# A change to a kernel

A Trainium2 kernel in raw Bass. Each change is traced through the code before it is run; then its result is given, and at the end why.

## The inputs

From the reference program:

~~~python
kernel_name = 'mk_xattn_seq_d4_seqx_r4_0c6d8c'
~~~

The reference program's inputs, by name, type and shape:

~~~text
x: float32 [2, 1024, 256]
ctx_1024: float32 [2, 77, 256]
mask_1xS2_bf0: bool [1, 77]
L0_xattn_norm1_scale: float32 [256]
L0_xattn_norm2_scale: float32 [256]
L0_xattn_Wq: float32 [256, 256]
L0_xattn_bq: float32 [256]
L0_xattn_Wk: float32 [256, 256]
L0_xattn_bk: float32 [256]
L0_xattn_Wv: float32 [256, 256]
L0_xattn_bv: float32 [256]
L0_xattn_Wz: float32 [256, 256]
L0_xattn_bz: float32 [256]
L0_xattn_Wgz: float32 [256, 256]
L0_xattn_bgz: float32 [256]
L0_xattn_Wgh: float32 [256, 256]
L0_xattn_bgh: float32 [256]
L0_xattn_Wg1: float32 [256, 64]
L0_xattn_bg1: float32 [64]
L0_xattn_Wg2: float32 [64, 256]
L0_xattn_bg2: float32 [256]
L0_xattn_Wgc1: float32 [256, 64]
L0_xattn_bgc1: float32 [64]
L0_xattn_Wgc2: float32 [64, 256]
L0_xattn_bgc2: float32 [256]
L0_xattn_Awq: float32 [256, 256]
L0_xattn_abq: float32 [256]
L0_xattn_Awk: float32 [256, 256]
L0_xattn_abk: float32 [256]
L0_xattn_Awv: float32 [256, 256]
L0_xattn_abv: float32 [256]
L0_xattn_Awo: float32 [256, 256]
L0_xattn_abo: float32 [256]
L0_xattn_Wf1: float32 [256, 1024]
L0_xattn_bf1: float32 [1024]
L0_xattn_Wf2: float32 [1024, 256]
L0_xattn_bf2: float32 [256]
L1_xattn_norm1_w: float32 [256]
L1_xattn_norm1_b: float32 [256]
L1_xattn_norm2_w: float32 [256]
L1_xattn_norm2_b: float32 [256]
L1_xattn_norm3_w: float32 [256]
L1_xattn_norm3_b: float32 [256]
L1_xattn_gamma1: float32 [256]
L1_xattn_gamma2: float32 [256]
L1_xattn_fc1_w: float32 [4, 256]
L1_xattn_fc1_b: float32 [4]
L1_xattn_fc2_w: float32 [256, 4]
L1_xattn_fc2_b: float32 [256]
L2_xattn_Wq: float32 [256, 256]
L2_xattn_bq: float32 [256]
L2_xattn_Wk: float32 [256, 256]
L2_xattn_bk: float32 [256]
L2_xattn_Wv: float32 [256, 256]
L2_xattn_bv: float32 [256]
L2_xattn_Wo: float32 [256, 256]
L2_xattn_ln_gamma: float32 [256]
L2_xattn_ln_beta: float32 [256]
L3_xattn_m_norm_w: float32 [256]
L3_xattn_in_proj_w: float32 [256, 1288]
L3_xattn_conv_w: float32 [768, 4]
L3_xattn_conv_b: float32 [768]
L3_xattn_dt_bias: float32 [8]
L3_xattn_A_log: float32 [8]
L3_xattn_D_skip: float32 [8]
L3_xattn_gnorm_w: float32 [512]
L3_xattn_out_proj_w: float32 [512, 256]
L3_xattn_ca_ln_w: float32 [256]
L3_xattn_ca_ln_b: float32 [256]
L3_xattn_Wq: float32 [256, 256]
L3_xattn_Wk: float32 [256, 256]
L3_xattn_Wv: float32 [256, 256]
L3_xattn_Wo: float32 [256, 256]
~~~

## The kernel

This version passes the check below. Parts that the changes do not touch are left out, as marked.

~~~python
from contextlib import ExitStack
import numpy as np
import concourse.bass as bass
from concourse import mybir
F32 = mybir.dt.float32
BF16 = mybir.dt.bfloat16
I32 = mybir.dt.int32
U8 = mybir.dt.uint8
ALU = mybir.AluOpType
ACT = mybir.ActivationFunctionType
AX = mybir.AxisListType
P = 128
B, S, D, M = 2, 1024, 256, 77
DC = D // P
T = 512
J = S // T
# ... lines 17 to 27 left out
    vec, at = {}, 0
# ... lines 29 to 93 left out
def xattn_stack_kernel(nc, xT, ctxT, mask, maskc, vecs, m0, m1, m2, rows6, consts, outT):
    vcol, nvec, mats, sizes = layout()
    with ExitStack() as ctx:
# ... lines 97 to 141 left out
        before, home = {}, {}
# ... lines 143 to 154 left out
        def sem(name):
            name = home.get(name, name)
            if name not in sems:
                sems[name] = ctx.enter_context(nc.semaphore(name))
            return sems[name]
        def after(name, n):
            return sem(name), n + before.get(name, 0)
        X = sb("X", [P, DC, B, S])
# ... lines 163 to 170 left out
        VS = sb("VS", [M, 2, B, D])
# ... lines 172 to 177 left out
        ps = ctx.enter_context(nc.psum_tensor("ps", [P, 8, 512], F32))
        def cn(name, rows=P):
            return CN[0:rows, CONST[name][0]:CONST[name][1]]
        def v(name, k=0):
            return VC[:, vcol[name][0] + k:vcol[name][0] + k + 1]
        def w(name, chunks):
            which, lo, hi = mats[name]
            return (WA, WA, WB)[which][:, lo:hi].rearrange("p (c n) -> p c n", c=chunks)
# ... lines 186 to 200 left out
        H = c1.take(DC, B, J, T + 1)
# ... lines 202 to 210 left out
        WGB = KB[:, 0:DC * D // 2].bitcast(BF16).rearrange(
# ... lines 212 to 222 left out
        UNITS = range(B * J)
# ... lines 224 to 230 left out
        QS = [c3.take(DC, T) for _ in range(B)]
        PX = [c3.take(8 * T + 256) for _ in range(B)]
        PT = [a[:, 0:6 * T].rearrange("p (k t) -> p k t", k=6) for a in PX]
        ST = [c3.take(DC, T) for _ in range(B)]
# ... lines 235 to 239 left out
        XC = [c3.take(DC, T) for _ in range(B)]
        RTB = [c3.take(T) for _ in range(B)]
        XCM = [XC, [c3.take(DC, T) for _ in range(B)]]
        FH = [[QS[b][:, k, :] if k < 2 else PT[b][:, k - 2, :] for k in range(8)] for b in range(B)]
        KEPT = sb("KEPT", [P, DC * B * M + 2 * D + 2 * P + B * 32])
        NXS = KEPT[:, 0:DC * B * M].rearrange("p (c n) -> p c n", c=DC)
        ECA, ECB = (KEPT[:, DC * B * M + k * D:DC * B * M + (k + 1) * D] for k in range(2))
        G6, GS = (KEPT[:, DC * B * M + 2 * D + k * P:DC * B * M + 2 * D + (k + 1) * P] for k in range(2))
# ... lines 248 to 260 left out
        U5 = c4r.take(T)
        WU = c4r.take(T)
# ... lines 263 to 265 left out
        USR = c4r.take(B, S)
        YSR = c4r.take(B, S)
# ... lines 268 to 270 left out
        XE = [PX[1][:, mo * 4 * T:(mo + 1) * 4 * T] for mo in range(DC)]
        O6 = [QS[n // 2][:, n % 2, :] for n in range(2 * B)]
        RD = [XC[n // 2][:, n % 2, :] for n in range(2 * B)]
        TILES = {0: ((0, 2, 0), (2, 3, 2), (3, 5, 0), (5, 6, 2), (6, 8, 0)),
# ... lines 275 to 281 left out
        XC1, SQ1 = XC + QS, ST + [PT[b][:, 0:2] for b in range(B)]
        RT1 = RTB + [PT[b][:, 2] for b in range(B)]
# ... lines 284 to 287 left out
        XB = [a.rearrange("p (c n) -> p c n", c=XBC) for a in xb]
        CV = [c7.take(XBC, T) for _ in range(B)]
# ... lines 290 to 293 left out
        STATE = [c7.take(DI) for _ in range(B)]
# ... lines 295 to 306 left out
        SQA = [xb[b][:, 0:DC * T].rearrange("p (c t) -> p c t", c=DC) for b in range(B)]
# ... lines 308 to 313 left out
        XT, WX, SE, YT = ([xb[b][:, k:k + 512] for b in range(B)] for k in (1024, 1536, 2048, 2560))
        LAM, ETR, DTR, LR = (ef[0][:, k * T:(k + 1) * T] for k in range(4))
        WR, RR = (ef[1][:, k * T:(k + 1) * T] for k in range(2))
        WM, EEN = (VB[:, k * T:(k + 1) * T].rearrange("p (s n) -> p s n", s=SUB) for k in range(2))
        free = sizes[1]
        SQL = [WA[:, free + b * DC * T:free + (b + 1) * DC * T].rearrange("p (c t) -> p c t", c=DC) for b in range(B)]
        RTL = [WA[:, free + (B * DC + b) * T:free + (B * DC + b + 1) * T] for b in range(B)]
        assert free + (B * DC + B) * T <= sizes[0]
        XL = [KB[:, b * DC * T:(b + 1) * DC * T].rearrange("p (c t) -> p c t", c=DC) for b in range(B)]
# ... lines 323 to 333 left out
        class Chain:
# ... lines 335 to 337 left out
            def link(self, ins):
                self.n += 1
                ins.then_inc(self.sem, 1)
                self.eng.wait_ge(self.sem, self.j * self.PER + (self.base + self.n))
# ... lines 342 to 344 left out
            def turn(self):
                assert self.n < self.PER, self.n
                self.eng.sem_inc(self.sem, self.PER - self.n)
# ... lines 348 to 350 left out
        def mm(out, lhsT, rhs, first=True, last=True):
            return nc.tensor.matmul(out, lhsT, rhs, start=first, stop=last)
# ... lines 353 to 367 left out
        def bank1(q, k):
            return ps[:, 2 * q + k, :]
        def part_of(q):
            return q % B, slice(q // B * T, (q // B + 1) * T)
        def rows(q):
            return slice(32 * q, 32 * q + 32)
        BS = range(B)
        MLP = ((0, 1, "square", 2, 3, 4, 5, 6, 7), (0, 1, "mean", 2, "square", 3, 4, "scores", 5, "turned", 6, 7))
# ... lines 376 to 380 left out
        NORMS = {"r1": 0, "r2": B * J, "l1": 2 * B * J, "x3": 3 * B * J, "r3": 4 * B * J, "l3": 4 * B * J + B}
        CENTRED = {"l1": 0, "x3": B * J, "l3": 2 * B * J}
        RT_OF = {"r1": RTR1, "r2": RTB, "l1": RT1, "x3": RTB, "l3": RTB}
        LAYER = {"a0": 0, "a2": 1, "a3": 2}
        SETS = {"a0": 0, "a2": 2 * B * J, "a3": 6 * B * J}
        CHUNKS = {"a0": 0, "a2": 4 * J, "a3": 8 * J}
        KEYS = {"a0": 0, "a2": 2, "a3": 6}
        PARTS = {"a0": 1, "a2": 2, "a3": 1}
        def norm_pe(pe, p, j, sq, mean, units=BS, at=bank, meanwhile=None):
            if mean:
                for b in units:
                    pe.wait_ge(*after("norm_sum", CENTRED[p] + n2(j, b)))
                    mm(at(b, 0), cn("mean"), sq[b][:, 0, :]).then_inc(sem("norm_mean"), 1)
            if meanwhile:
                meanwhile(0)
                meanwhile(1)
            for b in units:
                pe.wait_ge(*after("norm_sqs", NORMS[p] + n2(j, b)))
                mm(at(b, 1), cn("mean"), sq[b][:, 0, :]).then_inc(sem("norm_ms"), 1)
        def norm_act(act, p, j, src, sq, eps, mean, xc=None, units=BS, at=bank, table=True):
            for b in units:
                if mean:
                    act.wait_ge(*after("norm_xc", CENTRED[p] + n2(j, b)))
                nc.scalar.activation(sq[b][:, :, :], xc[b] if mean else src(b), ACT.Square).then_inc(sem("norm_sq"), 1)
            if table:
                nc.scalar.preload_act_table_set("natural_log_exp_and_others")
            for b in units:
                rt = RT_OF[p][b]
                act.wait_ge(*after("norm_ms", NORMS[p] + n2(j, b)))
# ... lines 410 to 416 stand in the diff
                for b in units:
                    dve.wait_ge(*after("norm_mean", CENTRED[p] + n2(j, b)))
                    nc.vector.tensor_tensor(xc[b], src(b), bc(at(b, 0), DC, 1), ALU.subtract).then_inc(sem("norm_xc"), 1)
            for b in units:
                dve.wait_ge(*after("norm_sq", NORMS[p] + n2(j, b)))
                nc.vector.tensor_tensor(sq[b][:, 0], sq[b][:, 0], sq[b][:, 1], ALU.add).then_inc(sem("norm_sqs"), 1)
            if between:
                between()
# ... lines 425 to 431 stand in the diff
                    last = mm(ps[:, K_BANK[p] + g, 0:B * M], feat(wk, c, g), CX[:, c, :], c == 0, c == DC - 1)
                last.then_inc(sem("kv_kp"), 1)
        def values_pe(pe, p, wv):
            for b in BS:
                for c in range(DC):
                    last = mm(ps[0:M, V_BANK[p], b * D:(b + 1) * D], CX[:, c, b * M:(b + 1) * M], wv[:, c, :], c == 0, c == DC - 1)
            last.then_inc(sem("kv_vp"), 1)
        def prep_act(act, p):
            act.wait_ge(*after("kv_vp", LAYER[p] + 1))
            if PARTS[p] == 1:
                nc.scalar.activation(VS[:, 0, :, :].rearrange("m b n -> m (b n)"), ps[0:M, V_BANK[p], :], ACT.Copy).then_inc(sem("kv_vs"), 1)
                return
            act.wait_ge(*after("vz", 1))
            for k in range(2):
                half = slice(16 * k, 16 * k + 16)
                ins = nc.scalar.activation(VS[:, k, :, :].rearrange("m b (h n) -> m (b h) n", n=32)[:, :, half],
                                           ps[0:M, V_BANK[p], :].rearrange("m (h n) -> m h n", n=32)[:, :, half], ACT.Copy)
            ins.then_inc(sem("kv_vs"), 1)
        def prep_dve(dve, p, bias):
            for g in range(2):
                keys = ps[:, K_BANK[p] + g, 0:B * M]
                dve.wait_ge(*after("kv_kp", 2 * LAYER[p] + g + 1))
                if p == "a3":
                    nc.vector.scalar_tensor_tensor(out=KF[:, 0, g, :, :], in0=keys.rearrange("p (b m) -> p b m", b=B), scalar=32 ** -0.5,
                                                   in1=bc(KEEP[:, :], B, 1), op0=ALU.mult, op1=ALU.mult).then_inc(sem("kv_kb"), 1)
                for k in range(PARTS[p]) if p != "a3" else ():
                    nc.vector.tensor_scalar(KF[:, k, g, :, :].rearrange("p b m -> p (b m)"), keys, v(bias, g),
                                            32 ** -0.5 if PARTS[p] == 1 else cn("half")[:, k:k + 1], ALU.add, ALU.mult).then_inc(sem("kv_kb"), 1)
# ... lines 460 to 465 left out
        def nunit(p, j, b):
            return LAYER[p] * B * J + n2(j, b)
        def attn_pe(pe, p, j, masked=False, qs=QS, ready=None, meanwhile=None):
            sets = key_sets(p)
            for i, (g, k) in enumerate(sets):
                for b in BS:
# ... lines 472 to 477 left out
                    for s in range(SUB):
                        for r in range(4):
                            row = slice(32 * r, 32 * r + 32)
# ... lines 481 to 487 left out
            for g in range(DC):
                for k in range(PARTS[p]):
# ... lines 490 to 492 left out
                    for b in BS:
# ... lines 494 to 499 left out
                        for r in range(4):
                            row = slice(32 * r, 32 * r + 32)
                            mm(bank(b, r)[0:M, :], KF[row, k, g, b, :], qs[b][row, g, :], True, False)
                        for r in range(4):
                            row = slice(32 * r, 32 * r + 32)
# ... lines 505 to 517 left out
        def attn_act(act, p, j, bias=0.0, table=True, meanwhile=None):
# ... lines 519 to 605 left out
            sp.dma_start(WB[:, :], m2).then_inc(sem("ld_w12"), 16)
# ... lines 607 to 659 left out
        def _(pe):
# ... lines 661 to 715 left out
            with pe.Fori(0, J) as j:
# ... lines 717 to 729 left out
                for b in BS:
                    pe.wait_ge(*after("gg", n2(j, b)))
                    for k, (lo, mo, to) in enumerate(((0, 0, 3), (0, 1, 1), (64, 0, 0), (64, 1, 2))):
                        if k == 2:
                            pe.wait_ge(*after("zg", nk(j, 4, 2 * b + 1)))
                        mm(bank(b, to), WA[lo:lo + 64, mats["Wg2c"][1] + mo * P:mats["Wg2c"][1] + (mo + 1) * P], GG[b][lo:lo + 64, :]).then_inc(sem("gam_mm"), 1)
# ... lines 736 to 749 left out
            def memory():
                pe.wait_ge(*after("ld_kv0", 16))
                keys_pe(pe, "a0", w("Awk", 2))
                values_pe(pe, "a0", w("Awv", 2))
                pe.wait_ge(*after("kv_kb", KEYS["a0"] + 2))
                pe.wait_ge(*after("kv_vs", LAYER["a0"] + 1))
# ... lines 756 to 779 left out
            pe.wait_ge(*after("kv_kb", KEYS["a0"] + 2))
            pe.wait_ge(*after("kv_vs", LAYER["a0"] + 1))
            def attention0(j):
                attn_pe(pe, "a0", j)
                for b in BS:
                    pe.wait_ge(*after("att_ctx", nchunk("a0", j, 1, b)))
                    for mo in range(DC):
                        for c in range(DC):
                            mm(bank(b, mo), feat(w("Awo", 2), c, mo), ST[b][:, c, :], c == 0, False)
                        for c in range(DC):
                            last = mm(bank(b, mo), feat(w("Wv", 2), c, mo), XN[:, c, b, tj(j)], False, c == DC - 1)
# ... lines 791 to 797 stand in the diff
                        last = mm(at[:, s * M:(s + 1) * M], X[:, c, b, t:t + P], NXS[:, c, b * M:(b + 1) * M], c == 0, c == DC - 1)
                last.then_inc(sem("b1_sc"), 1)
            def turned1(q, at):
                pe.wait_ge(*after("b1_pn", q + 1))
                for s in range(SUB):
                    last = nc.tensor.transpose(at[0:M, s * P:(s + 1) * P], PR[q % B][q // B][:, s, 0:M], cn("ident"))
                last.then_inc(sem("b1_tr"), 1)
            def mlp(j):
                items = MLP[j]
                for i in range(len(items) + 1):
                    for b in BS:
                        at = bank(b, i % 2)
                        if i >= 2 and i < len(items):
                            read = items[i - 2]
                            if read == "mean":
                                pe.wait_ge(*after("norm_xc", CENTRED["l1"] + b + 1))
                            elif read == "square":
                                pe.wait_ge(*after("norm_ln", (NORMS["l1"] if j else NORMS["r2"] + B) + b + 1))
# ... lines 816 to 821 left out
                        item = items[i] if i < len(items) else None
                        if item == "mean":
                            pe.wait_ge(*after("norm_sum", CENTRED["l1"] + b + 1))
                            mm(at, cn("mean"), SQ1[b][:, 0, :]).then_inc(sem("norm_mean"), 1)
                        elif item == "square":
                            pe.wait_ge(*after("norm_sqs", (NORMS["l1"] if j else NORMS["r2"] + B) + b + 1))
                            mm(at, cn("mean"), ST[b][:, 0, :]).then_inc(sem("norm_ms"), 1)
                        elif item == "scores":
                            scores1(b, at)
                        elif item == "turned":
                            turned1(b, at)
                        elif item is not None:
                            if item == 0:
                                pe.wait_ge(*after("norm_xn", NORMS["r2"] + n2(j, b)))
                                pe.wait_ge(*after("xr", n2(1, b)))
                            for c in range(DC):
                                last = mm(at, feat(w("Wf1", 2), c, item), XCM[j][b][:, c, :], c == 0, c == DC - 1)
# ... lines 839 to 846 left out
                            if k == 7:
                                last.then_inc(sem("f2_mm"), 1)
            attention0(0)
            queries(1)
            norm_pe(pe, "r2", 0, ST, False)
            for b in BS:
                pe.wait_ge(*after("norm_ln", NORMS["r2"] + b + 1))
                pe.wait_ge(*after("xr", n2(0, b)))
            attention0(1)
# ... lines 856 to 875 stand in the diff
            for mo in range(DC):
                for c in range(DC):
                    mm(ps[:, 3, mo:mo + 1], feat(w("Wq3", 2), c, mo), v("cab", c), c == 0, c == DC - 1)
# ... lines 879 to 902 stand in the diff
                    last = mm(ps[:, to + g, :], USR[rows(g), 0, t * P:(t + 1) * P], YSR[rows(g), 0, half * T:(half + 1) * T])
                last.then_inc(sem("p1"), 1)
            def maxima1(t):
                if t >= 2:
                    pe.wait_ge(*after("mn", t + 3))
                for half in range(2):
                    g = 2 * (t % 2) + half
                    last = mm(ps[:, 4 + g, :], USR[rows(g), 1, t * P:(t + 1) * P], YSR[rows(g), 1, half * T:(half + 1) * T])
                last.then_inc(sem("p1"), 1)
            def turned(b, to):
                pe.wait_ge(*after("mx4", b + 1))
                for t in range(SUB * J):
                    last = nc.tensor.transpose(ps[:, to + t // 4, (t % 4) * P:(t % 4 + 1) * P], MX4[:, t, :], cn("ident"))
                last.then_inc(sem("mr_mm"), 1)
            def weights(n, m, read):
                b, half = n // 2, n % 2
                first, past, to = TILES[n][m]
                if read:
                    pe.wait_ge(*after("p2e", read))
                for k in range(first, past):
                    g = k % 4
                    last = mm(ps[:, to + k - first, :], YSR[rows(g), b, k * P:(k + 1) * P], USR[rows(g), b, half * T:(half + 1) * T])
                last.then_inc(sem("p2"), 1)
            def values(n, i):
# ... lines 927 to 930 left out
                for g in range(4):
                    k = 4 * i + g
                    last = mm(ps[rows(g), KEEPS[n], :], UTK[:, g, 32 * (B * i + b):32 * (B * i + b) + 32], PE1[n % 2][:, k * T:(k + 1) * T], i == 0, i == 1)
                last.then_inc(sem("o6_mm"), 1)
            def den(n):
                pe.wait_ge(*after("o6c", n + 1))
                mm(ps[:, KEEPS[n], :], cn("row")[:, 1:2].broadcast_to([P, P]), O6[n]).then_inc(sem("den_mm"), 1)
            def output(n):
                pe.wait_ge(*after("oo", n + 1))
                for mo in range(DC):
                    if n:
                        pe.wait_ge(*after("x2", 2 * (n - 1) + mo + 1))
# ... lines 943 to 952 stand in the diff
            pe.wait_ge(*after("mn", 2))
            maxima(3, 0)
            pe.wait_ge(*after("mn", 3))
            linear(1, 4)
            pe.wait_ge(*after("mn", 4))
            turned(0, 0)
            pe.wait_ge(*after("xev", 2))
            maxima1(0)
# ... lines 961 to 1009 left out
            def output2(j):
                for b in BS:
                    pe.wait_ge(*after("att_ctx", nchunk("a2", j, 1, b)))
# ... lines 1013 to 1016 left out
            def first_squares(g):
                for b in BS:
                    if g == 0:
                        pe.wait_ge(*after("norm_sqs", NORMS["x3"] + b + 1))
                        mm(bank(0, 2 + b), cn("mean"), SQ2[b][:, 0, :]).then_inc(sem("norm_ms"), 1)
                    else:
                        pe.wait_ge(*after("ra_sqs", b + 1))
                        mm(bank(0, 2 + b), cn("mean"), SQA[b][:, 0, :]).then_inc(sem("ra_ms"), 1)
# ... lines 1025 to 1035 left out
                mm(bank(b, 0), cn("mean"), SQ2[b][:, 0, :]).then_inc(sem("norm_mean"), 1)
# ... lines 1037 to 1077 left out
                        mm(bank(0, 2 + u), cn("mean"), SQL[u][:, 0, :]).then_inc(sem("norm_mean"), 1)
# ... lines 1079 to 1082 left out
                        mm(bank(0, 2 + u), cn("mean"), SQL[u][:, 0, :]).then_inc(sem("norm_ms"), 1)
# ... lines 1084 to 1087 left out
                        mm(ps[:, 6 + u, :], cn("mean"), SQ7[u][:, 0, :]).then_inc(sem("norm_ms"), 1)
# ... lines 1089 to 1096 left out
                    pe.wait_ge(sem("rows"), 1)
# ... lines 1098 to 1106 left out
                    mm(ps[:, 7, :], cn("last"), RN[0]).then_inc(sem("een_mm"), 1)
# ... lines 1108 to 1191 left out
                        mm(bank(0, 2 + b), cn("mean"), SQL[b][:, 0, :]).then_inc(sem("norm_mean"), 1)
                    else:
                        pe.wait_ge(*after("norm_sqs", NORMS["l3"] + B + b + 1))
                        mm(bank(0, 2 + b), cn("mean"), SQL[b][:, 0, :]).then_inc(sem("norm_ms"), 1)
# ... lines 1196 to 1218 left out
        def _(act):
# ... lines 1220 to 1291 left out
            def queries(j, b):
                for mo in range(DC):
                    act.wait_ge(*after("q0_mm", nk(j, 4, 2 * b + mo)))
                    nc.scalar.activation(QS[b][:, mo, :], bank(b, 2 * j + mo), ACT.Identity, bias=cb("CQb", mo)).then_inc(sem("att_q"), 1)
# ... lines 1296 to 1298 left out
            def inverse_root(n, at, rt, eps):
                act.wait_ge(*after("norm_ms", n))
                nc.scalar.activation(rt, at, ACT.Ln, bias=cn(eps)).then_inc(sem("norm_ln"), 1)
                act.wait_ge(*after("norm_ln", n))
                nc.scalar.activation(rt, rt, ACT.Exp, scale=-0.5).then_inc(sem("norm_rt"), 1)
            def weighted(q):
                b, span = part_of(q)
                act.wait_ge(*after("norm_xn", NORMS["l1"] + q + 1))
                for c in range(DC):
                    nc.scalar.activation(X[:, c, b, span], XC1[q][:, c, :], ACT.Identity, bias=v("l1b2", c), scale=v("l1w2", c)).then_inc(sem("f"), 1)
# ... lines 1309 to 1312 left out
            def turned1(q, at):
                act.wait_ge(*after("b1_tr", q + 1))
                nc.scalar.activation(PT1[q], at[0:M, :], ACT.Copy).then_inc(sem("b1_pt"), 1)
            def mlp(j):
                for i, item in enumerate(MLP[j]):
                    if item in ("square", "scores"):
                        nc.scalar.preload_act_table_set("natural_log_exp_and_others")
                    for b in BS:
                        if item == "mean":
                            act.wait_ge(*after("norm_xc", CENTRED["l1"] + b + 1))
                            nc.scalar.activation(SQ1[b], XC1[b], ACT.Square).then_inc(sem("norm_sq"), 1)
                        elif item == "square":
                            inverse_root((NORMS["l1"] if j else NORMS["r2"] + B) + b + 1, bank(b, i % 2), RTB[b], "eps5" if j else "eps6")
                        elif item == "scores":
                            exponentials(b)
                        elif item == "turned":
                            turned1(b, bank(b, i % 2))
                        else:
                            act.wait_ge(*after("f1_mm", nk(j, 16, 2 * item + b)))
                            nc.scalar.activation(FH[b][item], bank(b, i % 2), ACT.Gelu_apprx_tanh, bias=v("bf1", item)).then_inc(sem("ff"), 1)
                        if j and item == 3:
                            weighted(b)
            for b in BS:
                queries(0, b)
            attn_act(act, "a0", 0)
            for b in BS:
                squares(0, b)
                queries(1, b)
            for b in BS:
                inverse_root(NORMS["r2"] + b + 1, bank(b, 1), RTB[b], "eps6")
            act.wait_ge(*after("norm_xn", NORMS["r2"] + B))
            attn_act(act, "a0", 1, table=False)
            for b in BS:
                squares(1, b)
            mlp(0)
# ... lines 1348 to 1354 stand in the diff
                turned1(q, bank1(q, 1))
            act.wait_ge(*after("h4_mm", 1))
# ... lines 1357 to 1376 stand in the diff
                nc.scalar.activation(PE1[n % 2][:, first * T:past * T], ps[:, to:to + past - first, :].rearrange("p k n -> p (k n)"), ACT.Exp).then_inc(sem("p2e"), 1)
            def den(n):
                act.wait_ge(*after("den_mm", n + 1))
                nc.scalar.activation(RD[n], ps[:, KEEPS[n], :], ACT.Ln).then_inc(sem("d_ln"), 1)
                act.wait_ge(*after("d_ln", n + 1))
                nc.scalar.activation(RD[n], RD[n], ACT.Exp, scale=-1.0).then_inc(sem("d_r"), 1)
            for n in range(2 * B):
                if n == 1:
                    act.wait_ge(*after("xe", 2))
# ... lines 1386 to 1392 left out
            def queries2(j):
                for b in BS:
                    for mo in range(DC):
# ... lines 1396 to 1398 left out
                        nc.scalar.activation(QS[b][:, mo, :], bank(b, 2 * j + mo), ACT.Identity, bias=v("bq2", mo)).then_inc(sem("att_q"), 1)
            def first_roots(g, b):
                for u in BS:
                    if g == 0 and b == 0:
                        act.wait_ge(*after("norm_ms", NORMS["x3"] + u + 1))
                        nc.scalar.activation(RT2[u], bank(0, 2 + u), ACT.Ln, bias=cn("eps5")).then_inc(sem("norm_ln"), 1)
                    elif g == 0:
                        act.wait_ge(*after("norm_ln", NORMS["x3"] + u + 1))
                        nc.scalar.activation(RT2[u], RT2[u], ACT.Exp, scale=-0.5).then_inc(sem("norm_rt"), 1)
                    elif b == 0:
                        act.wait_ge(*after("ra_ms", u + 1))
                        nc.scalar.activation(RTA[u], bank(0, 2 + u), ACT.Ln, bias=cn("eps5")).then_inc(sem("ra_ln"), 1)
                    else:
                        act.wait_ge(*after("ra_ln", u + 1))
                        nc.scalar.activation(RTA[u], RTA[u], ACT.Exp, scale=-0.5).then_inc(sem("ra_rt"), 1)
# ... lines 1414 to 1416 left out
            for b in BS:
                act.wait_ge(*after("norm_xc", CENTRED["x3"] + b + 1))
# ... lines 1419 to 1423 left out
            for b in BS:
                nc.scalar.activation(SQ7[b], X[:, :, b, T:2 * T], ACT.Square).then_inc(sem("norm_sq"), 1)
            for piece, b, j, s in mamba_order():
                n = 4 * j + s
                if piece == "in":
# ... lines 1429 to 1431 left out
                    elif k == 0 and b:
                        act.wait_ge(*after("norm_xn", NORMS["r3"] + B))
# ... lines 1434 to 1441 left out
                    nc.scalar.activation(CV[b][:, k, :], bank(b, k % 4), ACT.Identity, bias=v("convb", k), scale=v("convw", 4 * k + TAPS - 1)).then_inc(sem(of("iev", b)), 1)
# ... lines 1443 to 1480 left out
                elif piece == "s1":
# ... lines 1482 to 1485 left out
                    for h in range(HM):
                        head = slice(h * PD, (h + 1) * PD)
                        col = 32 * (B * j + b) + h
                        ins = nc.scalar.activation(SE[b][:, head], STATE[b][:, head], ACT.Copy, scale=EEN[:, s, col:col + 1])
# ... lines 1490 to 1498 left out
                    nc.scalar.activation(EF[b], ZF[b], ACT.Square).then_inc(sem(of("sq", b)), 1)
# ... lines 1500 to 1525 left out
        def _(dve):
            begin(dve, "vector")
            ch = Chain(dve, "dve_step")
            TT, TS, STT = nc.vector.tensor_tensor, nc.vector.tensor_scalar, nc.vector.scalar_tensor_tensor
# ... lines 1530 to 1561 left out
            for k in range(2):
# ... lines 1563 to 1565 left out
                ins = nc.vector.tensor_copy(WGB[:, k, :], w("Wgh", 2)[:, k, :])
# ... lines 1567 to 1603 left out
            def sweep(j, dst, gate=lambda q: UGB[q % B]):
                for q in range(2 * B + 1):
                    if q >= 1:
                        jj, b = (q - 1) // B, (q - 1) % B
                        span = slice(1, T + 1)
# ... lines 1609 to 1657 left out
            dve.sem_inc(sem("decided"), 1)
            dve.wait_ge(*after("wf1", 2))
            dve.wait_ge(*after("mz", 1))
            def added0(j):
                for b in BS:
                    for mo in range(DC):
                        xd = X[:, mo, b, tj(j)]
                        dve.wait_ge(*after("xr_mm", nk(j, 4, 2 * b + mo)))
                        ch.link(STT(out=xd, in0=bank(b, mo), scalar=cb("xob", mo), in1=xd, op0=ALU.add, op1=ALU.add))
                        ins = TT(xd, xd, H[:, mo, b, j, 1:T + 1], ALU.add)
                    ins.then_inc(sem("xr"), 1)
                for b in BS:
                    dve.wait_ge(*after("norm_sq", NORMS["r2"] + n2(j, b)))
                    TT(ST[b][:, 0], ST[b][:, 0], ST[b][:, 1], ALU.add).then_inc(sem("norm_sqs"), 1)
            def normed0(j):
                for b in BS:
                    dve.wait_ge(*after("norm_rt", NORMS["r2"] + n2(j, b)))
                    TT(XCM[j][b], xs(b, j), bc(RTB[b], DC, 1), ALU.mult).then_inc(sem("norm_xn"), 1)
            def mlp_added(j):
                for b in BS:
                    dve.wait_ge(*after("f2_mm", n2(j, b)))
                    for mo in range(DC):
# ... lines 1680 to 1688 stand in the diff
                    sc = at("scores")(q, 0)[:, 0:HALF].rearrange("p (h m) -> p h m", h=4)
                    ch.link(nc.vector.tensor_reduce(MX[:, b, k, 0:4], sc, AX.X, ALU.max, negate=True))
                    TT(PR[b][k][:, 0:4, 0:M], sc, bc(MX[:, b, k, 0:4], M, 2), ALU.add).then_inc(sem("b1_sh"), 1)
                for q in units:
                    dve.wait_ge(*after("b1_ex", q + 1))
                    b, k = q % B, q // B
                    ch.link(nc.vector.tensor_reduce(RS[:, b, k, 0:4], PR[b][k][:, 0:4, 0:M], AX.X, ALU.add))
                    nc.vector.reciprocal(RS[:, b, k, 0:4], RS[:, b, k, 0:4]).then_inc(sem("b1_ri"), 1)
            attn_dve(dve, "a0", 0)
            added0(0)
            attn_dve(dve, "a0", 1, lambda: normed0(0))
            added0(1)
            normed0(1)
# ... lines 1702 to 1739 stand in the diff
            for c in range(4):
                TS(w("Wout", 4)[:, c, :], w("Wout", 4)[:, c, :], v("gnw", c), None, ALU.mult)
            def maxima(i, at):
                dve.wait_ge(*after("p1", i + 1))
                nc.vector.tensor_reduce(MN[:, 0, 2 * i:2 * i + 2], ps[:, at:at + 4, :].rearrange("p (t k) n -> p t (k n)", t=2), AX.X, ALU.max,
                                        negate=True).then_inc(sem("mn"), 1)
            def maxima1(t):
                at = 4 + 2 * (t % 2)
                dve.wait_ge(*after("p1", t + 5))
                nc.vector.tensor_reduce(MN[:, 1, t:t + 1], ps[:, at:at + 2, :].rearrange("p k n -> p (k n)"), AX.X, ALU.max, negate=True).then_inc(sem("mn"), 1)
# ... lines 1750 to 1756 left out
            def lowered(b, at):
                dve.wait_ge(*after("mr_mm", b + 1))
                TT(USR[:, b, :], USR[:, b, :], ps[:, at:at + 2, :].rearrange("p k n -> p (k n)"), ALU.add).then_inc(sem("um"), 1)
# ... lines 1760 to 1766 left out
            def added(n):
                b, half = n // 2, n % 2
                for mo in range(DC):
                    xd = X[:, mo, b, half * T:(half + 1) * T]
# ... lines 1771 to 1797 left out
            def added2(j):
                for b in BS:
                    for mo in range(DC):
                        xd = X[:, mo, b, tj(j)]
# ... lines 1802 to 1804 left out
            def weighted2(j):
                for b in BS:
                    dve.wait_ge(*after("norm_xn", NORMS["x3"] + n2(j, b)))
                    for c in range(DC):
                        TS(X[:, c, b, tj(j)], XC[b][:, c, :], v("lg2", c), v("lb2", c), ALU.mult, ALU.add).then_inc(sem("x3"), 1)
            def first_sums():
                for b in BS:
                    dve.wait_ge(*after("norm_sq", NORMS["x3"] + b + 1))
                    TT(SQ2[b][:, 0], SQ2[b][:, 0], SQ2[b][:, 1], ALU.add).then_inc(sem("norm_sqs"), 1)
            def first_normed():
                for b in BS:
                    dve.wait_ge(*after("norm_rt", NORMS["x3"] + b + 1))
                    TT(XC[b], XC[b], bc(RT2[b], DC, 1), ALU.mult).then_inc(sem("norm_xn"), 1)
                weighted2(0)
                dve.wait_ge(*after("x3", 4))
                for b in BS:
                    ins = TT(SQA[b], X[:, :, b, 0:T], X[:, :, b, 0:T], ALU.mult)
# ... lines 1822 to 1827 stand in the diff
                TT(SQ2[b][:, 0, :], X[:, 0, b, tj(0)], X[:, 1, b, tj(0)], ALU.add).then_inc(sem("norm_sum"), 1)
            for b in BS:
                dve.wait_ge(*after("norm_mean", CENTRED["x3"] + b + 1))
                TT(XC[b], xs(b, 0), bc(bank(b, 0), DC, 1), ALU.subtract).then_inc(sem("norm_xc"), 1)
            attn_dve(dve, "a2", 1, first_sums, None, first_normed)
            for b in BS:
                dve.wait_ge(*after("ra_rt", b + 1))
                TT(XN3[b], X[:, :, b, 0:T], bc(RTA[b], DC, 1), ALU.mult).then_inc(sem("ra_xn"), 1)
            added2(1)
            norm_dve(dve, "x3", 1, lambda b: xs(b, 1), RTB, lambda b: XC[b], True, XC, ST)
            weighted2(1)
            prep_dve(dve, "a3", None)
            TS(IDB, cn("ident"), 1.0, None, ALU.mult)
            ch.link(TS(FUTB, cn("future"), 1.0, None, ALU.mult))
            for b in BS:
                dve.wait_ge(*after("norm_sq", NORMS["r3"] + b + 1))
                TT(SQ7[b][:, 0], SQ7[b][:, 0], SQ7[b][:, 1], ALU.add).then_inc(sem("norm_sqs"), 1)
            def conv(b, j, first):
# ... lines 1846 to 1848 left out
                for tap in range(TAPS - 1):
                    for k in (first, first + 1):
                        ins = STT(out=CV[b][:, k, :], in0=XB[b][:, k, tap:tap + T], scalar=v("convw", 4 * k + tap), in1=CV[b][:, k, :],
                                  op0=ALU.mult, op1=ALU.add)
                        if tap == TAPS - 2:
                            ins.then_inc(sem(of("cv", b)), 1)
                    if tap < TAPS - 2:
                        ch.link(ins)
            def sums3(j):
                for u in BS:
                    TT(SQL[u][:, 0, :], X[:, 0, u, tj(j)], X[:, 1, u, tj(j)], ALU.add).then_inc(sem("norm_sum"), 1)
            def centred3(j):
                for u in BS:
                    dve.wait_ge(*after("norm_mean", CENTRED["l3"] + n2(j, u)))
                    TT(XL[u], xs(u, j), bc(bank(0, 2 + u), DC, 1), ALU.subtract).then_inc(sem("norm_xc"), 1)
                dve.wait_ge(*after("norm_xc", CENTRED["l3"] + n2(j, 1)))
            def squares3():
                for u in BS:
                    ins = TT(SQL[u], XL[u], XL[u], ALU.mult)
                ch.link(ins)
                for u in BS:
                    TT(SQL[u][:, 0], SQL[u][:, 0], SQL[u][:, 1], ALU.add).then_inc(sem("norm_sqs"), 1)
            def scaled3(j):
                for u in BS:
                    dve.wait_ge(*after("norm_rt", NORMS["l3"] + n2(j, u)))
                    TT(XL[u], XL[u], bc(RTL[u], DC, 1), ALU.mult).then_inc(sem("norm_xn"), 1)
            h3 = lambda a: a.rearrange("p (h n) -> p h n", h=HM)
            c3d = lambda a: a.rearrange("p (c n) -> p c n", c=4)
            for piece, b, j, s in mamba_order():
# ... lines 1878 to 1894 left out
                elif piece == "l3" and s == 4:
                    for u in BS:
                        dve.wait_ge(*after("norm_ms", NORMS["l3"] + u + 1))
# ... lines 1898 to 1901 left out
                        TT(XN3[B + u], X[:, :, u, T:2 * T], bc(RT7[u], DC, 1), ALU.mult).then_inc(sem("norm_xn"), 1)
                elif piece == "dt":
# ... lines 1904 to 1911 left out
                    for k in range(SUB):
                        at = slice(k * P, (k + 1) * P)
                        ins = nc.vector.tensor_tensor_scan(LR[:, at], cn("ones"), LAM[:, at], 0.0, ALU.mult, ALU.add)
                    ins.then_inc(sem("rows"), 1)
                    dve.wait_ge(sem("rows"), 1)
# ... lines 1917 to 1936 left out
                elif piece == "s3":
# ... lines 1938 to 1940 left out
                    for c in range(4):
                        yc = YT[b][:, c * P:(c + 1) * P]
                        ins = STT(out=yc, in0=CV[b][:, c, sub], scalar=v("dskip", c), in1=yc, op0=ALU.mult, op1=ALU.add)
                    ch.link(ins)
                    TT(ZF[b][:, :, sub], c3d(YT[b]), ZF[b][:, :, sub], ALU.mult).then_inc(sem(of("y7", b)), 1)
                elif piece == "out":
# ... lines 1947 to 1951 left out
                    for mo in range(DC):
# ... lines 1953 to 1955 left out
                        ins = TT(xd, t, xd, ALU.add)
                    ins.then_inc(sem(of("x4", b)), 1)
            def output3(j):
                for b in BS:
                    for mo in range(DC):
                        xd = X[:, mo, b, tj(j)]
                        dve.wait_ge(*after("y_mm3", nk(j, 4, 2 * b + mo)))
                        ins = TT(xd, bank(b, mo), xd, ALU.add)
# ... lines 1964 to 2048 left out
~~~

## The check

Each version is built for the chip and then run in the instruction-level simulator with its race detector on. The run must end, and the outputs must be finite and agree with the reference within bounds. A version can fail by a data race, a semaphore race, a deadlock, NaN or inf, wrong values, a read of memory that it has not written, or a refusal by the build. The simulator fills memory that was never written with NaN and refuses most reads of bytes that still belong to an earlier tile. The race detector takes semaphore waits and drains, with what follows from them, as order. Queue order serves between TensorE's matmuls and transposes, except in the row-tile case below; on another engine it does not order a compute instruction's write after an earlier compute instruction's read, whatever the distance. It also counts as data races, when nothing orders them, two engines on one PSUM bank and 32-partition quadrant, reads included; two matmuls from different row tiles of one tiling mode into one bank and quadrant; and two Pool instructions in which different Q7 cores both read or both write the same 16 partitions, the cores being counted from each operand's start partition. A wait on an engine's compute instruction covers its earlier compute instructions. Most reads of SBUF or PSUM bytes last written under another tensor's name are refused, padding included.

## Change 1, to the kernel above

~~~diff
--- before.py
+++ after.py
@@ -410,7 +410,7 @@
                 nc.scalar.activation(rt, at(b, 1), ACT.Ln, bias=cn(eps)).then_inc(sem("norm_ln"), 1)
                 act.wait_ge(*after("norm_ln", NORMS[p] + n2(j, b)))
                 nc.scalar.activation(rt, rt, ACT.Exp, scale=-0.5).then_inc(sem("norm_rt"), 1)
-        def norm_dve(dve, p, j, src, rt, out, mean, xc=None, sq=None, units=BS, at=bank, between=None):
+        def norm_dve(dve, p, j, src, rt, out, mean, xc=None, sq=None, units=BS, at=bank, between=None, then=None):
             if mean:
                 for b in units:
                     nc.vector.tensor_tensor(sq[b][:, 0, :], src(b)[:, 0], src(b)[:, 1], ALU.add).then_inc(sem("norm_sum"), 1)
@@ -425,7 +425,9 @@
             for b in units:
                 dve.wait_ge(*after("norm_rt", NORMS[p] + n2(j, b)))
                 nc.vector.tensor_tensor(out(b), xc[b] if mean else src(b), bc(rt[b], DC, 1), ALU.mult).then_inc(sem("norm_xn"), 1)
-        K_BANK, V_BANK = {"a0": 2, "a2": 6, "a3": 6}, {"a0": 6, "a2": 5, "a3": 2}
+                if then:
+                    then(b)
+        K_BANK, V_BANK = {"a0": 2, "a2": 0, "a3": 6}, {"a0": 6, "a2": 2, "a3": 2}
         def keys_pe(pe, p, wk):
             for g in range(2):
                 for c in range(DC):
@@ -791,7 +793,9 @@
                         last.then_inc(sem("xr_mm"), 1)
             def scores1(q, at):
                 b, span = part_of(q)
-                pe.wait_ge(*after("f", DC * (q + 1)))
+                pe.wait_ge(*after("f", DC * (q + 1) if q < B else DC * B + q - 1))
+                if q >= B:
+                    pe.wait_ge(*after("fd", q - 1))
                 for s in range(SUB):
                     for c in range(DC):
                         t = span.start + s * P
@@ -856,20 +860,28 @@
             mlp(0)
             mlp(1)
             pe.wait_ge(*after("x1", B * J))
-            norm_pe(pe, "l1", 0, SQ1, True, UNITS[B:], bank1)
+            for q in UNITS[B:]:
+                pe.wait_ge(*after("norm_sum", CENTRED["l1"] + q + 1))
+                mm(bank1(q, 0), cn("mean"), SQ1[q][:, 0, :]).then_inc(sem("norm_mean"), 1)
+            pe.wait_ge(*after("ld_w12", 16))
+            for q in UNITS[B:]:
+                pe.wait_ge(*after("norm_xc", CENTRED["l1"] + q + 1))
+            keys_pe(pe, "a2", w("Wk2", 2))
+            for q in UNITS[B:]:
+                pe.wait_ge(*after("norm_sqs", NORMS["l1"] + q + 1))
+                mm(bank1(q, 1), cn("mean"), SQ1[q][:, 0, :]).then_inc(sem("norm_ms"), 1)
+            values_pe(pe, "a2", w("Wv2", 2))
             for q in UNITS[B:]:
                 scores1(q, bank1(q, 0))
             for q in UNITS[B:]:
                 turned1(q, bank1(q, 1))
+            pe.wait_ge(*after("kv_kb", KEYS["a2"] + 4))
             for q in UNITS:
                 pe.wait_ge(*after("b1_pt", q + 1))
                 last = mm(ps[rows(q), 0, :], NF[0:M, q % B, :], PT1[q])
             last.then_inc(sem("h4_mm"), 1)
-            pe.wait_ge(*after("ld_w12", 16))
-            keys_pe(pe, "a2", w("Wk2", 2))
             pe.wait_ge(*after("u5", 1))
-            mm(ps[:, 2, :], G6, U5).then_inc(sem("wu_mm"), 1)
-            values_pe(pe, "a2", w("Wv2", 2))
+            mm(ps[:, 3, :], G6, U5).then_inc(sem("wu_mm"), 1)
             pe.wait_ge(*after("wu", 1))
             mm(ps[:, 4, :], cn("same"), WU).then_inc(sem("var_mm"), 1)
             pe.wait_ge(*after("ld_w3", 16))
@@ -879,24 +891,26 @@
                 for c in range(DC):
                     last = mm(ps[:, 3, 2 + mo:3 + mo], feat(w("Wo2", 2), c, mo), v("bv2", c), c == 0, c == DC - 1)
             last.then_inc(sem("q3b_mm"), 1)
+            def linear(mo, to):
+                for q in UNITS:
+                    last = mm(ps[:, to + q, :], ECA[rows(q), mo * P:(mo + 1) * P], U5[rows(q)])
+                last.then_inc(sem("e_mm"), 1)
+            pe.wait_ge(*after("v_ln", 1))
+            linear(0, 4)
             pe.wait_ge(*after("u6", 1))
             for s in range(SUB):
                 last = nc.tensor.transpose(ps[:, 1, s * P:(s + 1) * P], U6[:, s * P:(s + 1) * P], cn("ident"))
             last.then_inc(sem("ut_mm"), 1)
             pe.wait_ge(*after("ut", 1))
-            pe.wait_ge(*after("q3w", 1))
+            pe.wait_ge(*after("q3c", 1))
+            pe.wait_ge(*after("kv_kb", KEYS["a2"] + 4))
+            pe.wait_ge(*after("kv_vs", LAYER["a2"] + 1))
             for q in UNITS:
                 mm(ps[:, q, :], cn("copy")[rows(q)], U6[rows(q)]).then_inc(sem("rep_mm"), 1)
-            pe.wait_ge(*after("kv_kb", KEYS["a2"] + 4))
-            pe.wait_ge(*after("kv_vs", LAYER["a2"] + 1))
-            pe.wait_ge(*after("v_ln", 1))
+            pe.wait_ge(*after("xev", 1))
             for q in UNITS:
                 mm(ps[:, 4 + q, :], GS[rows(q)], U6[rows(q)]).then_inc(sem("rep_mm"), 1)
             pe.wait_ge(*after("us", B * J))
-            def linear(mo, to):
-                for q in UNITS:
-                    last = mm(ps[:, to + q, :], ECA[rows(q), mo * P:(mo + 1) * P], U5[rows(q)])
-                last.then_inc(sem("e_mm"), 1)
             def maxima(i, to):
                 for g in range(4):
                     t, half = 2 * i + g // 2, g % 2
@@ -943,10 +957,8 @@
                     mm(ps[:, OUTS[mo], :], ECB[:, mo * P:(mo + 1) * P], O6[n]).then_inc(sem("x2_mm"), 1)
             def queries2(j, batches):
                 lin_pe(pe, "q2_mm", j, w("Wq2", 2), lambda b, c: X[:, c, b, tj(j)], (2 * j, 2 * j + 1), None, batches)
-            linear(0, 0)
             pe.wait_ge(*after("ys", B * J))
             maxima(0, 4)
-            pe.wait_ge(*after("xev", 1))
             maxima(1, 0)
             pe.wait_ge(*after("mn", 1))
             maxima(2, 4)
@@ -1348,7 +1360,10 @@
             mlp(1)
             norm_act(act, "l1", 0, None, SQ1, "eps5", True, XC1, UNITS[B:], bank1)
             for q in UNITS[B:]:
-                weighted(q)
+                b, span = part_of(q)
+                act.wait_ge(*after("norm_xn", NORMS["l1"] + q + 1))
+                nc.scalar.activation(X[:, 0, b, span], XC1[q][:, 0, :], ACT.Identity, bias=v("l1b2", 0), scale=v("l1w2", 0)).then_inc(sem("f"), 1)
+            prep_act(act, "a2")
             for q in UNITS[B:]:
                 exponentials(q)
             for q in UNITS[B:]:
@@ -1357,20 +1372,25 @@
             nc.scalar.activation(U5, ps[:, 0, :], ACT.Gelu, bias=v("fc1b")).then_inc(sem("h4"), 1)
             nc.scalar.preload_act_table_set("natural_log_exp_and_others")
             nc.scalar.activation(cb("A"), v("alog"), ACT.Exp).then_inc(sem("expa"), 1)
-            prep_act(act, "a2")
             act.wait_ge(*after("var_mm", 1))
             nc.scalar.activation(VR, ps[:, 4, :], ACT.Ln, bias=cn("eps5")).then_inc(sem("v_ln"), 1)
             act.wait_ge(*after("v_ln", 1))
             nc.scalar.activation(VR, VR, ACT.Exp, scale=-0.5).then_inc(sem("v_r"), 1)
             act.wait_ge(*after("ut_mm", 1))
             nc.scalar.activation(UTK.rearrange("p s n -> p (s n)"), ps[:, 1, :], ACT.Copy).then_inc(sem("ut"), 1)
-            for q in UNITS:
+            def linear(mo):
+                act.wait_ge(*after("e_mm", mo + 1))
+                nc.scalar.activation(XE[mo], ps[:, 4:8, :].rearrange("p q n -> p (q n)"), ACT.Copy).then_inc(sem("xev"), 1)
+            linear(0)
+            for q in UNITS[:B]:
                 b, span = part_of(q)
                 act.wait_ge(*after("rep_mm", q + 1))
                 nc.scalar.activation(USR[:, b, span], ps[:, q, :], ACT.Copy).then_inc(sem("us"), 1)
-            for mo in range(DC):
-                act.wait_ge(*after("e_mm", mo + 1))
-                nc.scalar.activation(XE[mo], ps[:, 4 * mo:4 * mo + 4, :].rearrange("p q n -> p (q n)"), ACT.Copy).then_inc(sem("xev"), 1)
+            for q in UNITS[B:]:
+                b, span = part_of(q)
+                act.wait_ge(*after("rep_mm", B * J + q + 1))
+                nc.scalar.activation(YSR[:, b, span], ps[:, 4 + q, :], ACT.Identity, bias=cn("row")[:, 2:3]).then_inc(sem("ys"), 1)
+            linear(1)
             def weights(n, m):
                 first, past, to = TILES[n][m]
                 act.wait_ge(*after("p2", DONE[n] + m + 1))
@@ -1680,9 +1700,13 @@
                         xd = X[:, mo, b, tj(j)]
                         ins = STT(out=xd, in0=bank(b, 2 + mo), scalar=v("bf2", mo), in1=xd, op0=ALU.add, op1=ALU.add)
                     ins.then_inc(sem("x1"), 1)
-            def context1(units, at):
+            def weighted1(q):
+                b, span = part_of(q)
+                dve.wait_ge(*after("norm_xn", NORMS["l1"] + q + 1))
+                TS(X[:, 1, b, span], XC1[q][:, 1, :], v("l1w2", 1), v("l1b2", 1), ALU.mult, ALU.add).then_inc(sem("fd"), 1)
+            def context1(units, at, between=None, then=None):
                 dve.wait_ge(*after("x1", units[-1] + 1))
-                norm_dve(dve, "l1", 0, lambda q: X[:, :, part_of(q)[0], part_of(q)[1]], RT1, lambda q: XC1[q], True, XC1, SQ1, units, at("mean"))
+                norm_dve(dve, "l1", 0, lambda q: X[:, :, part_of(q)[0], part_of(q)[1]], RT1, lambda q: XC1[q], True, XC1, SQ1, units, at("mean"), between, then)
                 for q in units:
                     dve.wait_ge(*after("b1_sc", q + 1))
                     b, k = q % B, q // B
@@ -1702,38 +1726,39 @@
             mlp_added(0)
             context1(UNITS[:B], lambda item: lambda q, k: bank(q, MLP[1].index(item) % 2))
             mlp_added(1)
-            context1(UNITS[B:], lambda item: bank1)
+            context1(UNITS[B:], lambda item: bank1, lambda: prep_dve(dve, "a2", "bk2"), weighted1)
             dve.wait_ge(*after("h4", 1))
             TS(U5, U5, cn("row")[:, 0:1], None, ALU.add).then_inc(sem("u5"), 1)
-            prep_dve(dve, "a2", "bk2")
             dve.wait_ge(*after("wu_mm", 1))
             dve.wait_ge(*after("u5", 1))
-            TT(WU, ps[:, 2, :], U5, ALU.mult).then_inc(sem("wu"), 1)
+            TT(WU, ps[:, 3, :], U5, ALU.mult).then_inc(sem("wu"), 1)
             dve.wait_ge(*after("ld_w3", 16))
             dve.wait_ge(*after("ld_mask", 32))
             ch.link(nc.vector.tensor_copy(KEEP[:, :], MKU[:, :].bitcast(U8)[:, 0:M]))
             TS(NEG3[:, :].rearrange("p (h m) -> p h m", h=4), bc(KEEP[:, :], 4, 1), cn("neg"), None, ALU.mult)
             ch.link(nc.vector.tensor_copy(ONESB[:, :], cn("ones")))
             TS(KEEP[:, :], KEEP[:, :], -1.0, 1.0, ALU.mult, ALU.add)
-            for c in range(DC):
-                TS(w("Wdt", 2)[:, c, :], w("Wdt", 2)[:, c, :], v("mnw", c), None, ALU.mult)
-                ins = TS(w("Win", 2)[:, c, :], w("Win", 2)[:, c, :], v("mnw", c), None, ALU.mult)
-            ch.link(ins)
-            dve.sem_inc(sem("w3ready"), 1)
             dve.wait_ge(*after("q3b_mm", 1))
-            for c in range(DC):
-                TS(w("Wq3", 2)[:, c, :], w("Wq3", 2)[:, c, :], v("caw", c), None, ALU.mult)
             nc.vector.tensor_copy(CB[:, 11:13], ps[:, 3, 2:4])
             ch.link(nc.vector.tensor_copy(CB[:, 7:9], ps[:, 3, 0:2]))
+            dve.sem_inc(sem("q3c"), 1)
             TS(cb("negm")[0:M], MKC[0:M, :].bitcast(U8)[:, 0:1], -1e9, None, ALU.mult)
-            dve.sem_inc(sem("q3w"), 1)
             ET_A = cb("A")
             dve.wait_ge(*after("expa", 1))
             ch.link(TS(ET_A, ET_A, -1.0, None, ALU.mult))
             dve.wait_ge(*after("v_r", 1))
             ch.link(TT(U6, U5, VR, ALU.mult))
             TS(U6, U6, cn("row")[:, 1:2], None, ALU.add).then_inc(sem("u6"), 1)
-            for q in UNITS:
+            for c in range(DC):
+                TS(w("Wdt", 2)[:, c, :], w("Wdt", 2)[:, c, :], v("mnw", c), None, ALU.mult)
+                ins = TS(w("Win", 2)[:, c, :], w("Win", 2)[:, c, :], v("mnw", c), None, ALU.mult)
+            ch.link(ins)
+            dve.sem_inc(sem("w3ready"), 1)
+            for q in UNITS[B:]:
+                b, span = part_of(q)
+                dve.wait_ge(*after("rep_mm", q + 1))
+                nc.vector.tensor_copy(USR[:, b, span], ps[:, q, :]).then_inc(sem("us"), 1)
+            for q in UNITS[:B]:
                 b, span = part_of(q)
                 dve.wait_ge(*after("rep_mm", B * J + q + 1))
                 TS(YSR[:, b, span], ps[:, 4 + q, :], cn("row")[:, 2:3], None, ALU.add).then_inc(sem("ys"), 1)
@@ -1822,6 +1847,10 @@
                 ch.link(ins)
                 for b in BS:
                     TT(SQA[b][:, 0], SQA[b][:, 0], SQA[b][:, 1], ALU.add).then_inc(sem("ra_sqs"), 1)
+            for c in range(DC):
+                ins = TS(w("Wq3", 2)[:, c, :], w("Wq3", 2)[:, c, :], v("caw", c), None, ALU.mult)
+            ch.link(ins)
+            dve.sem_inc(sem("q3w"), 1)
             attn_dve(dve, "a2", 0)
             added2(0)
             for b in BS:
~~~

### Trace

1. Hunks in order.
 - `norm_dve` gains `then`. `K_BANK["a2"]` goes 6→0 (banks 0, 1) and `V_BANK["a2"]` 5→2.
 - `scores1` waits on `f` 5, 6 and `fd` 1, 2 for q = 2, 3.
 - PE: the l1 norm of units 2, 3 is written out, with `keys_pe` of a2 inside it and `values_pe` after it. A `kv_kb` wait precedes bank 0's h4 matmuls. `wu_mm` moves to bank 3.
 - PE: `linear(0, 4)` goes before the U6 transposes, `q3w` becomes `q3c`, the `kv_*` waits precede the first rep group, and `xev` 1 precedes the second.
 - PE: `linear(0,0)` and an `xev` wait are removed.
 - ACT: only X[:, 0] is written for q = 2, 3. `prep_act` is earlier.
 - ACT: `XE[0]` is written early from banks 4-7, and USR/YSR are split.
 - DVE: `weighted1` (`fd`); `prep_dve` inside the norm; WU read from bank 3; weight scaling later; USR/YSR shares; Wq3 scaling and `q3w` before `attn_dve(a2,0)`.

2. `between` and `then`. Positionally, `context1(UNITS[B:], lambda item: bank1, lambda: prep_dve(...), weighted1)` reaches `units, at("mean"), between, then`. The first context call passes None twice. The names match.

3. Are banks 0, 1 free when `keys_pe` writes? In MLP[1] (12 items), items 6 and 7 stand at i = 10, 11, so banks 0/1 and 4/5 are read by ACT's Gelu. The f2 matmuls consume its output, and their result is read before `x1`. PE has waited `x1` ≥ 4. Bank 2 for values was an f2 accumulator read by `mlp_added`, also under `x1`. Closed.

4. Deadlock around keys? PE needs `ld_w12` and `norm_xc` of 2 and 3. DVE issues both centring ops after `norm_mean`, then sums after ACT's Square, then `between`, which waits `kv_kp` 3, 4. PE has no further need of DVE for those. PE then takes `norm_sqs`, issued before `between`. ACT gets `norm_ms` and gives `norm_rt`. The cycle is absent. Any waits of the SP queue before the `WB` load are left out, as is the producer of `vz`, which ACT now needs earlier.

5. Bank overlap in that window. DVE reads 0, 1 for KF; PE writes 5, 7 (ms) and 2 (values); ACT reads 5, 7 only after `norm_ms`. During keys, g = 1 goes to bank 1 while DVE may read bank 0. These are different banks, which the Trainium skill's PSUM page permits. Scores go to 4 and 6, whose means DVE has read (`norm_xc` waited). Transposes go to 5, 7 after `b1_pn`, which follows ACT's Ln. Clean.

6. `weighted1`: `TS(X[:, 1, b, span], XC1[q][:, 1, :], ...)`. Question: does DVE's write of X race with its own earlier reads (the sum and the subtract)? The line `dve.wait_ge(*after("norm_xn", NORMS["l1"] + q + 1))` waits on a later DVE instruction and covers them. It also makes XC1 visible. The Trainium skill's VectorE page says a same-engine read-after-write needs a semaphore, and this is one. ACT reads XC1[q][:, 0] and writes X[:, 0], disjoint from DVE's half. Scale and bias are the same in both.

7. Counts of `f`: `weighted(b)` for q = 0, 1 gives 4; q = 2, 3 add one each, 5 and 6. The wait is `DC * B + q - 1` = 5, 6. `fd`: q-1 = 1, 2. Both match. `f` now ends at 6 instead of 8. Whether a left-out line waits for 7 or 8, or whether the left-out `home`/`before` table puts a name behind `f`, cannot be seen.

8. ACT: after f 6 it waits `kv_vp` 2. PE issues values after the ms matmuls and before scores, so this is satisfied. Copy needs no special table set, and the Exp of `exponentials` still finds the set loaded by `norm_act`.

9. Bank 0 for h4: `kv_kb` KEYS+4 = 6, from 2 for a0 and 2×2 for a2. DVE's reads of 0 and 1 are finished. The count is reachable, since DVE issued them before `norm_rt`.

10. Bank 3: PE writes G6·U5, DVE reads it into WU, PE waits `wu`, then var goes to 4 and q3/Wo2 columns 0..3 go to bank 3. The overwrite follows the read. DVE copies columns 0:2 and 2:4 after `q3b_mm` and links, then `sem_inc(q3c)`. The linked wait makes the increment follow completion. The rep matmul q = 3 into bank 3 waits `q3c`.

11. `linear(0, 4)` into 4..7: bank 4 was read by the VR Ln, and PE waits `v_ln`. Banks 5-7 had their transposes and scores read before `b1_pt`, already waited. Four row tiles go to four different banks. U5 is complete under `u5`. ECA's producer is in left-out lines.

12. `XE[0]` = PX[1][:, 0:2048] overlays SQ1[3] and RT1[3]. The last readers are PE's ms matmul and DVE's `norm_xn`, both before `u5`, hence before `e_mm` 1. Does U6 or VR lie there? U5 and USR are live beside XE in the earlier order and come from the same carver `c4r`; the exact lines are left out.

13. Order between engines: PE linear → wait `u6` → transposes into bank 1 (keys read in step 9) → `ut`. ACT: v_ln, v_r, ut, then XE[0]. DVE: `q3b_mm`, `expa`, `v_r`, U6, and the weight scaling comes after `u6`. No wait looks forward. The second rep group waits `xev` 1, so banks 4..7 are read. The first group waits `kv_vs` 2 for bank 2.

14. Two engines now increment `us`: ACT q = 0, 1 from banks 0, 1 at `rep_mm` 1, 2; DVE q = 2, 3 from banks 2, 3 at 3, 4. `ys`: DVE q = 0, 1 from 4, 5 at `rep_mm` 5, 6; ACT q = 2, 3 from 6, 7 at 7, 8. Can different increments meet a wait? Both printed waits are `B * J` = 4; for `ys` that is the total, so all four are required and the set is unique; for `us` all four are required only through the `xev` 1 wait before it, since `xev` counts on the same semaphore. No bank is shared. ACT's bias form equals the DVE add.

15. Maxima: `maxima(0,4)` follows `ys` 4. `maxima(1,0)` needs banks 0-3 read, given by the four `us` increments, so the removed `xev` wait had only served the removed `linear(0,0)`. `linear(1,4)` follows `mn` 3; ACT reads 4:8 with `e_mm` 2 and gives `xev` 2 before `maxima1(0)`.

16. Wq3 scaling now sits before `attn_dve(dve, "a2", 0)`. The unscaled reads finished at `q3b_mm`, waited by DVE. Scaled reads in layer 3 need X after attention 2, such as `ra_xn`, which DVE issues after the linked scaling, so waits on those cover it. Win/Wdt also precede every later DVE signal. The added link is on a straight-line part; the Chain counts itself.

17. Weighing: no fault appears in the printed lines. The riskiest new access is the split `us`/`ys` eviction with shared semaphores, closed by the `xev` 1 wait before `pe.wait_ge(*after("us", B * J))` and by the `ys` wait. Next is the X write by DVE, closed by the `norm_xn` wait. What remains lies in left-out lines, among it the total of `f`, `vz`, and ECA's producer. The forecast is a pass.

Verdict before the run: it passes the check (chance of passing: 80 in 100).

### Result

The version passed the check. It also gave the right result on a Trainium2 chip.

## Why change 1 passed

A near version failed with a data race:

~~~text
PsumBankConflict: PSUM bank conflict (core 0): Activation READ(ps) and the earlier DVE READ(ps) both use PSUM bank 0, partitions 0-31, and nothing orders them: the earlier instruction is DVE instruction #301 and engine Activation is only synchronized with DVE instructions through #300.
Prior Instruction I-5243 : DVE TensorReduce wait:S[p1_g7_mm0]>=4 out=[dt.float32@AR_set+6662:[[26640, 128], [1, 2]]] in=[dt.float32@ps_set:[[4096, 128], [1024, 2], [1, 1024]]] op=AluOpType.max axis=AxisListType.X negate=True  update:S[mn_ra_ms_s70]++1
[cut]
~~~

From that version to this one:

~~~diff
--- before.py
+++ after.py
@@ -1381,5 +1381,5 @@
             def linear(mo):
                 act.wait_ge(*after("e_mm", mo + 1))
-                nc.scalar.activation(XE[mo], ps[:, 4 * (mo == 0):4 * (mo == 0) + 4, :].rearrange("p q n -> p (q n)"), ACT.Copy).then_inc(sem("xev"), 1)
+                nc.scalar.activation(XE[mo], ps[:, 4:8, :].rearrange("p q n -> p (q n)"), ACT.Copy).then_inc(sem("xev"), 1)
             linear(0)
             for q in UNITS[:B]:
~~~

The riskiest place is the second XE eviction. PE issues `linear(1, 4)`, which writes banks 4-7, after `pe.wait_ge(*after("mn", 3))`. At that point `maxima(2, 4)`, DVE's last reader of those banks, has finished. ACT waits `e_mm` 2 and reads `ps[:, 4:8, :]`. `maxima1(0)` writes banks 4 and 5 again only after `xev` 2.

The near version differs in one line: `4 * (mo == 0)` gives 4 for mo = 0 but 0 for mo = 1, so ACT read banks 0-3. The named DVE instruction #301 is a TensorReduce waiting for 4, reducing with max over a four-bank pattern and incrementing the `mn` semaphore. That is `maxima(3, 0)`, on banks 0-3. ACT's wait on `e_mm` 2 carries DVE's order through `mn` 3, matching "only synchronized with DVE instructions through #300". `mn` 4 is awaited by PE only after `linear(1, 4)`.

The deciding rule is that two engines on one PSUM bank and quadrant need an order, reads included. The message applies it, and the Trainium skill's PSUM page states it for the chip, where reads colliding with reads raise an error. The near version also reads a bank set that `linear(1, 4)` never wrote; its values were not run to a result.

The trace in hindsight. The forecast was right. Step 15 decided it: it places `linear(1, 4)` after `mn` 3, has ACT read 4:8 at `e_mm` 2, and puts `xev` 2 before `maxima1(0)`. Step 17 ranked the split `us`/`ys` eviction as riskiest, and it is closed by the `xev` 1 wait before the `us` wait and by the `ys` wait. Steps 4, 7, 11, 12 and 16 leaned on left-out lines: the producer of `vz`, any later wait on `f` above 6, ECA's producer, the storage of U6 and VR, and the readers of the scaled weights. The simulator pass settles these doubts for the check, and the correct chip result supports them there.

To carry over. When a change moves a matmul group to other PSUM banks, check that the evicting engine's slice names the same banks for every index, and that its wait carries the last other-engine reader of those banks.
